# First version of a fused graph-aggregation and top-2 expert layer, with five hand-synchronised engine programs and rolled group loops

A Trainium2 kernel in raw Bass, reviewed for correctness before it was run.

## The reference

~~~python
import numpy as np
import jax
import jax.numpy as jnp
def _softmax(x, axis=-1):
    return jax.nn.softmax(x, axis=axis)
def _gelu(x):
    return jax.nn.gelu(x, approximate=True)
def _silu(x):
    return jax.nn.silu(x)
def _sigmoid(x):
    return jax.nn.sigmoid(x)
def _layernorm(x, axis=-1, eps=1e-05):
    m = jnp.mean(x, axis=axis, keepdims=True)
    v = jnp.var(x, axis=axis, keepdims=True)
    return (x - m) / jnp.sqrt(v + eps)
def _scatter_add(tgt, idx, src, axis=0):
    return tgt.at[idx].add(src)
def _segment_sum(src, seg, n):
    return jax.ops.segment_sum(src, seg, n)
kernel_name = 'mk_adj_ffn_d1_adj_r2_ceec9e'
def setup_inputs(seed: int=0):
    np.random.seed(seed)
    _w = jnp.asarray
    def _rec_inputs():
        import jax
        import jax.numpy as jnp
        _gk = jax.random.key(seed)
        x = -0.0005207 + 1.001 * jax.random.normal(jax.random.fold_in(_gk, 1), (8192, 128), jnp.float32)
        _a = jax.random.bernoulli(jax.random.fold_in(_gk, 2), 0.00195312, (8192, 8192))
        _a = jnp.logical_or(_a, jnp.swapaxes(_a, -1, -2))
        _a = jnp.logical_or(_a, jnp.eye(8192, dtype=bool))
        _af = _a.astype(jnp.float32)
        _af = _af * jax.random.uniform(jax.random.fold_in(_gk, 3), (8192, 8192), jnp.float32, 0.05, 2.05)
        adj = _af
        return (x, adj)
    x, adj = _rec_inputs()
    def _L0_gnn_setup():
        import jax, jax.numpy as jnp
        import numpy as np
        N = 4096
        D = 128
        CUTOFF = 1.0
        MU = 1.0
        SIGMA = 0.5
        def sensitivity(r, mu, sigma):
            return jnp.exp(-(1.0 / r - 1.0 / mu) ** 2 / (2.0 * sigma * sigma))
        key = jax.random.key(seed)
        k_z, k_d, k_w = jax.random.split(key, 3)
        z = jax.random.normal(k_z, (N, D), dtype=jnp.float32)
        dist_matrix = jax.random.uniform(k_d, (N, N), dtype=jnp.float32) * 2.0 + 0.05
        W = jax.random.normal(k_w, (D, D), dtype=jnp.float32)
        B = jnp.zeros((D,), dtype=jnp.float32)
        return {'z': z, 'dist_matrix': dist_matrix, 'W': W, 'B': B}
    _L0_gnn_all = _L0_gnn_setup()
    _L0_gnn_in = {k: v for k, v in _L0_gnn_all.items() if k in ('W', 'B')}
    del _L0_gnn_all
    def _L0_ffn_setup():
        import jax, jax.numpy as jnp
        import numpy as np
        B, S, H, F, E, K = (8, 2048, 128, 256, 16, 2)
        EPS = 1e-05
        key = jax.random.key(seed)
        ks = jax.random.split(key, 9)
        sc = 0.02
        return {'x': jax.random.normal(ks[0], (B, S, H), dtype=jnp.float32), 'gate_w': jax.random.normal(ks[1], (H, E), dtype=jnp.float32) * sc, 'gate_b': jnp.zeros((E,), dtype=jnp.float32), 'w1': jax.random.normal(ks[2], (E, H, F), dtype=jnp.float32) * sc, 'b1': jnp.zeros((E, F), dtype=jnp.float32), 'w2': jax.random.normal(ks[3], (E, F, H), dtype=jnp.float32) * sc, 'b2': jnp.zeros((E, H), dtype=jnp.float32), 'gamma': jnp.ones((H,), dtype=jnp.float32), 'beta': jnp.zeros((H,), dtype=jnp.float32)}
    _L0_ffn_all = _L0_ffn_setup()
    _L0_ffn_in = {k: v for k, v in _L0_ffn_all.items() if k in ('gate_w', 'gate_b', 'w1', 'b1', 'w2', 'b2', 'gamma', 'beta')}
    del _L0_ffn_all
    return {'x': x, 'adj': adj, 'L0_gnn_W': _L0_gnn_in['W'], 'L0_gnn_B': _L0_gnn_in['B'], 'L0_ffn_gate_w': _L0_ffn_in['gate_w'], 'L0_ffn_gate_b': _L0_ffn_in['gate_b'], 'L0_ffn_w1': _L0_ffn_in['w1'], 'L0_ffn_b1': _L0_ffn_in['b1'], 'L0_ffn_w2': _L0_ffn_in['w2'], 'L0_ffn_b2': _L0_ffn_in['b2'], 'L0_ffn_gamma': _L0_ffn_in['gamma'], 'L0_ffn_beta': _L0_ffn_in['beta']}
def reference(x, adj, L0_gnn_W, L0_gnn_B, L0_ffn_gate_w, L0_ffn_gate_b, L0_ffn_w1, L0_ffn_b1, L0_ffn_w2, L0_ffn_b2, L0_ffn_gamma, L0_ffn_beta):
    import jax
    import jax.numpy as jnp
    def _L0_gnn_ref(z, dist_matrix, W, B):
        import jax, jax.numpy as jnp
        import numpy as np
        N = 4096
        D = 128
        CUTOFF = 1.0
        MU = 1.0
        SIGMA = 0.5
        def sensitivity(r, mu, sigma):
            return jnp.exp(-(1.0 / r - 1.0 / mu) ** 2 / (2.0 * sigma * sigma))
        msg = z @ W + B
        sens = sensitivity(dist_matrix, MU, SIGMA)
        weights = jnp.where(dist_matrix < CUTOFF, sens, 0.0)
        return weights @ msg
    def _L0_ffn_ref(x, gate_w, gate_b, w1, b1, w2, b2, gamma, beta):
        import jax, jax.numpy as jnp
        import numpy as np
        B, S, H, F, E, K = (8, 2048, 128, 256, 16, 2)
        EPS = 1e-05
        gate_logits = x @ gate_w + gate_b
        topk_vals, topk_idx = jax.lax.top_k(gate_logits, K)
        topk_w = jax.nn.softmax(topk_vals, axis=-1)
        h = jax.nn.relu(jnp.einsum('bsh,ehf->bsef', x, w1) + b1)
        expert_out = jnp.einsum('bsef,efh->bseh', h, w2) + b2
        sel = jnp.take_along_axis(expert_out, topk_idx[:, :, :, None], axis=2)
        moe = jnp.sum(topk_w[..., None] * sel, axis=2)
        y = x + moe
        mu = jnp.mean(y, axis=-1, keepdims=True)
        var = jnp.var(y, axis=-1, keepdims=True)
        return (y - mu) / jnp.sqrt(var + EPS) * gamma + beta
    x = x + _L0_gnn_ref(_layernorm(x, axis=-1), adj, L0_gnn_W, L0_gnn_B)
    x = x + _L0_ffn_ref(_layernorm(x, axis=-1)[None], L0_ffn_gate_w, L0_ffn_gate_b, L0_ffn_w1, L0_ffn_b1, L0_ffn_w2, L0_ffn_b2, L0_ffn_gamma, L0_ffn_beta)[0]
    return x
_drawn_inputs = setup_inputs
def setup_inputs(seed=0):
    import zlib
    import numpy as np
    out = dict(_drawn_inputs(seed))
    spreads = {'L0_gnn_B': (0.0, 0.335),
     'L0_ffn_gate_b': (0.0, 0.8),
     'L0_ffn_b1': (0.0, 2.0),
     'L0_ffn_b2': (0.0, 2.0),
     'L0_ffn_gamma': (1.0, 0.6),
     'L0_ffn_beta': (0.0, 0.8)}
    factors = {'L0_ffn_gate_w': 8.0, 'L0_ffn_w1': 8.0, 'L0_ffn_w2': 8.0}
    for name, (base, spread) in spreads.items():
        noise = np.random.default_rng([zlib.crc32(name.encode()), seed]).standard_normal(out[name].shape)
        drawn = base * np.exp(spread * noise) if base else spread * noise
        out[name] = jnp.asarray(drawn.astype(out[name].dtype))
    for name, factor in factors.items():
        out[name] = (out[name] * factor).astype(out[name].dtype)
    return out
~~~

## The kernel

A first version; none has passed the check yet.

The kernel computes both residual layers in one launch. A setup loop normalises all of x and keeps the messages in SBUF. A main loop then takes 512 rows at a time, streams their adjacency through a four-slot ring, turns it into weights by mask, Ln, Exp and a quadratic, transposes on the tensor engine and accumulates against the messages.
Each group then runs layer norm, gating, sixteen experts and the closing norm before its store. Inside the loops every cross-engine order is a counting semaphore whose threshold is written in terms of the loop index, and dependent vector steps are chained through one counter, `vec`.

~~~python
import concourse.bass as bass
from concourse import mybir
from contextlib import ExitStack
F32 = mybir.dt.float32
I32 = mybir.dt.int32
U32 = mybir.dt.uint32
ALU = mybir.AluOpType
ACT = mybir.ActivationFunctionType
P = 128
EPS = 1e-5
TINY = 1e-18
RSQRT_BITS = 1597463007.0
RSQRT_STEPS = 3
def gnn_moe_kernel(nc, x, adj, gnn_w, gnn_b, gate_w, gate_b, w1, b1, w2, b2, gamma, beta, out):
    N, D = x.shape
    E, _, F = w1.shape
    FT = F // P
    TB = 4
    ROWS = TB * P
    GROUPS = N // ROWS
    JC = 1024
    CHUNKS = N // JC
    RING = 4
    PAIRS = JC // (2 * P)
    PPG = CHUNKS * PAIRS
    WSLOTS = 4
    HALF = TB // 2
    adj_v = adj.rearrange("(g b p) j -> p g b j", b=TB, p=P)
    out_v = out.rearrange("(g b p) d -> p g b d", b=TB, p=P)
    x_v = x.rearrange("(t p) d -> p t d", p=P)
    ctx = ExitStack()
    with ctx:
        def sb(name, shape, dt=F32):
            return ctx.enter_context(nc.sbuf_tensor(name, shape, dt))
        def sem(name):
            return ctx.enter_context(nc.semaphore(name))
        chunk = sb("chunk", [P, RING, TB, JC])
        wT = sb("wT", [P, WSLOTS, 2 * ROWS])
        msg = sb("msg", [P, N // P, D])
        xs = sb("xs", [P, N // P, D])
        w1s = sb("w1s", [P, E, F])
        w2s = sb("w2s", [P, E, FT, D])
        b1s = sb("b1s", [P, E, FT])
        b2s = sb("b2s", [E, D])
        gws = sb("gws", [P, E])
        wgs = sb("wgs", [P, D])
        bg_bc = sb("bg_bc", [P, D])
        gb_bc = sb("gb_bc", [P, E])
        gamma_bc = sb("gamma_bc", [P, D])
        beta_bc = sb("beta_bc", [P, D])
        ident = sb("ident", [P, P])
        tiny = sb("tiny", [P, 1])
        minus2 = sb("minus2", [P, 1])
        carrier = sb("carrier", [1, 2])
        iota_e = sb("iota_e", [P, E])
        accT = sb("accT", [P, ROWS])
        x1 = sb("x1", [P, TB, D])
        y = sb("y", [P, TB, D])
        yT = sb("yT", [P, ROWS])
        h = sb("h", [P, 2, FT, ROWS])
        fin = sb("fin", [P, TB, D])
        stats = sb("stats", [P, TB, 6])
        mv = sb("mv", [P, TB, 2])
        var = sb("var", [P, TB])
        rstd = sb("rstd", [P, TB])
        nt = sb("nt", [P, TB])
        logits = sb("logits", [P, TB, E])
        top8 = sb("top8", [P, TB, 8])
        idx8 = sb("idx8", [P, TB, 8], U32)
        idxf = sb("idxf", [P, TB, 2])
        dv = sb("dv", [P, TB])
        ed = sb("ed", [P, TB])
        p1 = sb("p1", [P, TB])
        p2 = sb("p2", [P, TB])
        ga = sb("ga", [P, TB, E])
        gates = sb("gates", [P, TB, E])
        gatesT = sb("gatesT", [E, ROWS])
        tp = [ctx.enter_context(nc.psum_tensor(f"tp{i}", [P, 2 * ROWS], F32)) for i in range(2)]
        acc = ctx.enter_context(nc.psum_tensor("acc", [P, ROWS], F32))
        yp = [ctx.enter_context(nc.psum_tensor(f"yp{i}", [P, ROWS], F32)) for i in range(2)]
        misc = ctx.enter_context(nc.psum_tensor("misc", [P, ROWS], F32))
        loaded = [sem(f"chunk_loaded{i}") for i in range(RING)]
        weights_in = sem("weights_in")
        x_in = sem("x_in")
        masked = sem("masked")
        logged = sem("logged")
        inverted = sem("inverted")
        squared = sem("squared")
        turned = sem("turned")
        weighted = sem("weighted")
        added = sem("added")
        accT_out = sem("accT_out")
        ident_zero = sem("ident_zero")
        const_ok = sem("const_ok")
        vec = sem("vector_step")
        sca = sem("scalar_step")
        ln_ready = sem("ln_ready")
        misc_full = sem("misc_full")
        misc_read = sem("misc_read")
        hid_full = sem("hid_full")
        hid_act0 = sem("hid_act0")
        hid_act1 = sem("hid_act1")
        y_full = sem("y_full")
        y_read = sem("y_read")
        diff_ready = sem("diff_ready")
        exp_ready = sem("exp_ready")
        fin_ready = sem("fin_ready")
        stored = sem("stored")
        fin_free = sem("fin_free")
        block = ctx.enter_context(nc.Block())
        W_DMAS = 11
        CONSTS = 5
        MISC = 5
        SETUP_MISC = 2
        @block.sync
        def _(sp):
            sp.dma_start(xs[:, :, :], x_v).then_inc(x_in, 16)
            def load(g, c):
                sp.dma_start(chunk[:, c % RING, :, :],
                             adj_v[:, g, :, c * JC:(c + 1) * JC]).then_inc(loaded[c % RING], 16)
            for dst, src in ((wgs[:, :], gnn_w), (gws[:, :], gate_w),
                             (w1s[:, :, :], w1.rearrange("e h f -> h e f")),
                             (w2s[:, :, :, :], w2.rearrange("e (t f) h -> f e t h", t=FT)),
                             (b2s[:, :], b2),
                             (bg_bc[:, :], gnn_b.rearrange("(a d) -> a d", a=1).partition_broadcast(P)),
                             (gb_bc[:, :], gate_b.rearrange("(a d) -> a d", a=1).partition_broadcast(P)),
                             (gamma_bc[:, :], gamma.rearrange("(a d) -> a d", a=1).partition_broadcast(P)),
                             (beta_bc[:, :], beta.rearrange("(a d) -> a d", a=1).partition_broadcast(P))):
                sp.dma_start(dst, src).then_inc(weights_in, 16)
            for t in range(FT):
                with nc.allow_non_contiguous_dma(reason="one word per partition, once"):
                    sp.dma_start(b1s[:, :, t:t + 1],
                                 b1[:, t * P:(t + 1) * P].rearrange("e (f a) -> f e a", a=1)).then_inc(weights_in, 16)
            for c in range(RING):
                load(0, c)
            def group(g, last):
                for c in range(CHUNKS):
                    if last and c + RING >= CHUNKS:
                        break
                    sp.wait_ge(turned, (g * CHUNKS + c + 1) * PAIRS)
                    n = c + RING
                    load(g + n // CHUNKS, n % CHUNKS)
            with sp.Fori(0, GROUPS - 1) as g:
                group(g, False)
            group(GROUPS - 1, True)
        @block.gpsimd
        def _(pool):
            pool.memset(ident[:, :], 0.0).then_inc(ident_zero, 1)
            pool.memset(tiny[:, :], TINY).then_inc(const_ok, 1)
            pool.iota(iota_e[:, :], pattern=[[1, E]], base=0, channel_multiplier=0,
                      allow_small_or_imprecise_dtypes=True).then_inc(const_ok, 1)
            pool.wait_ge(ident_zero, 1)
            pool.affine_select(out=ident[:, :], in_=ident[:, :], compare_op=ALU.not_equal, fill=1.0,
                               base=0, pattern=[[-1, P]], channel_multiplier=1).then_inc(const_ok, 1)
            pool.sem_inc(fin_free, 1)
            with pool.Fori(0, GROUPS) as g:
                pool.wait_ge(fin_ready, g + 1)
                pool.dma_start(out_v[:, g, :, :], fin[:, :, :]).then_inc(stored, 16)
                pool.wait_ge(stored, (g + 1) * 16)
                pool.sem_inc(fin_free, 1)
            pool.wait_ge(stored, GROUPS * 16)
        @block.scalar
        def _(act):
            act.preload_act_table_set("natural_log_exp_and_others")
            act.sem_inc(weighted, 2)
            act.wait_ge(const_ok, CONSTS)
            def half(c, hb):
                return chunk[:, c % RING, hb * HALF:(hb + 1) * HALF, :]
            def log_half(g, c, hb):
                act.wait_ge(masked, (g * CHUNKS + c) * 2 + hb + 1)
                act.activation(half(c, hb), half(c, hb), ACT.Ln, bias=tiny[:, 0:1]).then_inc(logged, 1)
            def invert_half(g, c, hb):
                act.wait_ge(logged, (g * CHUNKS + c) * 2 + hb + 1)
                act.activation(half(c, hb), half(c, hb), ACT.Exp, scale=-1.0).then_inc(inverted, 1)
            def weigh(g, m):
                act.wait_ge(turned, g * PPG + m + 1)
                act.wait_ge(added, g * PPG + m + 1)
                act.activation(wT[:, m % WSLOTS, :], tp[m % 2][:, :], ACT.Exp, bias=minus2[:, 0:1],
                               scale=-2.0).then_inc(weighted, 1)
            def group(g, last):
                for c in range(CHUNKS):
                    n = c + 2
                    ahead = [lambda: log_half(g + n // CHUNKS, n % CHUNKS, 0),
                             lambda: log_half(g + n // CHUNKS, n % CHUNKS, 1),
                             lambda: invert_half(g + n // CHUNKS, n % CHUNKS, 0),
                             lambda: invert_half(g + n // CHUNKS, n % CHUNKS, 1)]
                    for k in range(PAIRS):
                        weigh(g, c * PAIRS + k)
                        if not (last and n >= CHUNKS):
                            ahead[k]()
                act.wait_ge(diff_ready, g + 1)
                act.activation(ed[:, :], dv[:, :], ACT.Exp).then_inc(exp_ready, 1)
                for e in range(E):
                    act.wait_ge(hid_full, g * E + e + 1)
                    act.wait_ge(y_full, g * E + e + 1)
                    act.activation(h[:, e % 2, 0, :], tp[e % 2][:, 0:ROWS], ACT.Relu,
                                   bias=b1s[:, e, 0:1]).then_inc(hid_act0, 1)
            for c in range(2):
                for hb in range(2):
                    log_half(0, c, hb)
                for hb in range(2):
                    invert_half(0, c, hb)
            with act.Fori(0, GROUPS - 1) as g:
                group(g, False)
            group(GROUPS - 1, True)
        @block.vector
        def _(dve):
            steps = [0]
            def plain_next():
                dve.tensor_copy(carrier[0:1, 1:2], carrier[0:1, 0:1])
            def link(ins, base, plain=False):
                steps[0] += 1
                ins.then_inc(vec, 1)
                dve.wait_ge(vec, base + steps[0])
                if plain:
                    plain_next()
            def half(c, hb):
                return chunk[:, c % RING, hb * HALF:(hb + 1) * HALF, :]
            def mask_half(g, c, hb):
                if hb == 0:
                    dve.wait_ge(loaded[c % RING], (g * (CHUNKS // RING) + c // RING + 1) * 16)
                dve.scalar_tensor_tensor(out=half(c, hb), in0=half(c, hb), scalar=1.0, in1=half(c, hb),
                                         op0=ALU.is_lt, op1=ALU.mult).then_inc(masked, 1)
            def square_half(g, c, hb):
                dve.wait_ge(inverted, (g * CHUNKS + c) * 2 + hb + 1)
                dve.scalar_tensor_tensor(out=half(c, hb), in0=half(c, hb), scalar=2.0, in1=half(c, hb),
                                         op0=ALU.subtract, op1=ALU.mult).then_inc(squared, 1)
            def rows_norm(src, dst, base, last_inc=None):
                for b in range(TB):
                    ins = dve.bn_stats(stats[:, b, :], src[:, b, :])
                link(ins, base, plain=True)
                for b in range(TB):
                    ins = dve.bn_aggr(mv[:, b, :], stats[:, b, :])
                link(ins, base)
                link(dve.tensor_scalar(var[:, :], mv[:, :, 1], EPS, None, ALU.add), base)
                link(dve.tensor_scalar(rstd[:, :].bitcast(I32), var[:, :].bitcast(I32), -0.5, RSQRT_BITS,
                                       ALU.mult, ALU.add), base)
                for _ in range(RSQRT_STEPS):
                    link(dve.tensor_tensor(nt[:, :], rstd[:, :], rstd[:, :], ALU.mult), base)
                    link(dve.tensor_tensor(nt[:, :], nt[:, :], var[:, :], ALU.mult), base)
                    link(dve.tensor_scalar(nt[:, :], nt[:, :], -0.5, 1.5, ALU.mult, ALU.add), base)
                    link(dve.tensor_tensor(rstd[:, :], rstd[:, :], nt[:, :], ALU.mult), base)
                for b in range(TB):
                    ins = dve.tensor_scalar(dst[:, b, :], src[:, b, :], mv[:, b, 0:1], rstd[:, b:b + 1],
                                            ALU.subtract, ALU.mult)
                if last_inc is None:
                    link(ins, base)
                else:
                    ins.then_inc(last_inc, 1)
            dve.memset(minus2[:, :], -2.0).then_inc(const_ok, 1)
            dve.memset(carrier[:, :], 0.0).then_inc(const_ok, 1)
            dve.wait_ge(const_ok, CONSTS)
            dve.wait_ge(x_in, 16)
            dve.wait_ge(weights_in, W_DMAS * 16)
            dve.sem_inc(misc_read, 1)
            SETUP_STEPS = 4 + 4 * RSQRT_STEPS
            with dve.Fori(0, GROUPS) as g:
                base = g * SETUP_STEPS
                steps[0] = 0
                rows_norm(xs[:, bass.ds(g * TB, TB), :], y, base, ln_ready)
                dve.wait_ge(misc_full, g * SETUP_MISC + 1)
                dve.tensor_copy(yT[:, :], misc[:, :]).then_inc(misc_read, 1)
                dve.wait_ge(misc_full, g * SETUP_MISC + 2)
                for b in range(TB):
                    ins = dve.tensor_tensor(msg[:, bass.ds(g * TB + b, 1), :].rearrange("p a d -> p (a d)"),
                                            misc[:, b * D:(b + 1) * D], bg_bc[:, :], ALU.add)
                ins.then_inc(misc_read, 1)
            for c in range(3):
                for hb in range(2):
                    mask_half(0, c, hb)
            for hb in range(2):
                square_half(0, 0, hb)
            SETUP_ALL = GROUPS * SETUP_STEPS
            POST_STEPS = 2 * (3 + 4 * RSQRT_STEPS) + 1 + 14
            def group(g, last):
                base = SETUP_ALL + g * POST_STEPS
                steps[0] = 0
                for c in range(CHUNKS):
                    for hb in range(2):
                        if not (last and c + 1 >= CHUNKS):
                            square_half(g + (c + 1) // CHUNKS, (c + 1) % CHUNKS, hb)
                    for hb in range(2):
                        if not (last and c + 3 >= CHUNKS):
                            mask_half(g + (c + 3) // CHUNKS, (c + 3) % CHUNKS, hb)
                results = SETUP_MISC * GROUPS + g * MISC
                dve.wait_ge(added, (g + 1) * PPG + WSLOTS)
                dve.tensor_copy(accT[:, :], acc[:, :]).then_inc(accT_out, 1)
                dve.wait_ge(misc_full, results + 1)
                dve.tensor_tensor(x1[:, :, :], misc[:, :].rearrange("p (b d) -> p b d", b=TB),
                                  xs[:, bass.ds(g * TB, TB), :], ALU.add).then_inc(misc_read, 1)
                dve.wait_ge(misc_read, 1 + results + 1)
                rows_norm(x1, y, base, ln_ready)
                dve.wait_ge(misc_full, results + 2)
                dve.tensor_copy(yT[:, :], misc[:, :]).then_inc(misc_read, 1)
                dve.wait_ge(misc_full, results + 3)
                for b in range(TB):
                    ins = dve.tensor_tensor(logits[:, b, :], misc[:, b * E:(b + 1) * E], gb_bc[:, :], ALU.add)
                ins.then_inc(misc_read, 1)
                dve.wait_ge(misc_read, 1 + results + 3)
                plain_next()
                for b in range(TB):
                    ins = dve.max(top8[:, b, :], logits[:, b, :])
                link(ins, base, plain=True)
                for b in range(TB):
                    ins = dve.max_index(idx8[:, b, :], top8[:, b, :], logits[:, b, :])
                link(ins, base)
                dve.tensor_tensor(dv[:, :], top8[:, :, 1], top8[:, :, 0], ALU.subtract).then_inc(diff_ready, 1)
                link(dve.tensor_copy(idxf[:, :, :], idx8[:, :, 0:2]), base)
                dve.wait_ge(exp_ready, g + 1)
                link(dve.tensor_scalar(p1[:, :], ed[:, :], 1.0, None, ALU.add), base)
                link(dve.reciprocal(p1[:, :], p1[:, :]), base)
                link(dve.tensor_tensor(p2[:, :], ed[:, :], p1[:, :], ALU.mult), base)
                for b in range(TB):
                    dve.tensor_scalar(ga[:, b, :], iota_e[:, :], idxf[:, b, 0:1], p1[:, b:b + 1],
                                      ALU.is_equal, ALU.mult)
                    ins = dve.tensor_scalar(gates[:, b, :], iota_e[:, :], idxf[:, b, 1:2], p2[:, b:b + 1],
                                            ALU.is_equal, ALU.mult)
                link(ins, base)
                dve.tensor_tensor(gates[:, :, :], gates[:, :, :], ga[:, :, :], ALU.add).then_inc(ln_ready, 1)
                dve.wait_ge(misc_full, results + 4)
                dve.tensor_copy(gatesT[:, :], misc[0:E, :]).then_inc(misc_read, 1)
                dve.wait_ge(misc_full, results + 5)
                dve.tensor_tensor(y[:, :, :], y[:, :, :], misc[:, :].rearrange("p (b d) -> p b d", b=TB),
                                  ALU.add).then_inc(misc_read, 1)
                dve.wait_ge(misc_read, 1 + results + 5)
                def combine(e):
                    dve.wait_ge(y_full, g * E + e + 1 + 2)
                    dve.wait_ge(y_read, g * E + e + 2)
                    for b in range(TB):
                        ins = dve.scalar_tensor_tensor(out=y[:, b, :], in0=yp[e % 2][:, b * D:(b + 1) * D],
                                                       scalar=gates[:, b, e:e + 1], in1=y[:, b, :],
                                                       op0=ALU.mult, op1=ALU.add)
                    ins.then_inc(y_read, 1)
                for e in range(E):
                    dve.wait_ge(hid_full, g * E + e + 1)
                    dve.wait_ge(y_full, g * E + e + 1)
                    dve.tensor_scalar(h[:, e % 2, 1, :], tp[e % 2][:, ROWS:2 * ROWS], b1s[:, e, 1:2], 0.0,
                                      ALU.add, ALU.max).then_inc(hid_act1, 1)
                    if e:
                        combine(e - 1)
                combine(E - 1)
                dve.wait_ge(y_read, (g + 1) * E + 2)
                rows_norm(y, y, base)
                def wide(t):
                    return t[:, :].unsqueeze(1).to_broadcast([P, TB, D])
                link(dve.tensor_tensor(y[:, :, :], y[:, :, :], wide(gamma_bc), ALU.mult), base)
                link(dve.tensor_tensor(y[:, :, :], y[:, :, :], wide(beta_bc), ALU.add), base)
                dve.wait_ge(fin_free, g + 1)
                dve.tensor_tensor(fin[:, :, :], y[:, :, :], x1[:, :, :], ALU.add).then_inc(fin_ready, 1)
                print("steps", steps[0], POST_STEPS)
            dve.sem_inc(y_read, 2)
            with dve.Fori(0, GROUPS - 1) as g:
                group(g, False)
            group(GROUPS - 1, True)
        @block.tensor
        def _(pe):
            pe.sem_inc(added, WSLOTS)
            pe.sem_inc(y_full, 2)
            pe.wait_ge(const_ok, CONSTS)
            pe.wait_ge(weights_in, W_DMAS * 16)
            def turn_rows(src):
                for b in range(TB):
                    ins = pe.transpose(misc[0:src.shape[2], b * P:(b + 1) * P], src[:, b, :], ident[:, :])
                ins.then_inc(misc_full, 1)
            with pe.Fori(0, GROUPS) as g:
                pe.wait_ge(ln_ready, g + 1)
                turn_rows(y)
                pe.wait_ge(misc_read, 1 + g * SETUP_MISC + 1)
                for b in range(TB):
                    ins = pe.matmul(misc[:, b * D:(b + 1) * D], yT[:, b * P:(b + 1) * P], wgs[:, :],
                                    start=True, stop=True)
                ins.then_inc(misc_full, 1)
                pe.wait_ge(misc_read, 1 + g * SETUP_MISC + 2)
            def group(g, last):
                def products(m):
                    pe.wait_ge(weighted, g * PPG + m + 1 + 2)
                    for k in range(2):
                        n = 2 * m + k
                        ins = pe.matmul(acc[:, :], msg[:, n, :], wT[:, m % WSLOTS, k * ROWS:(k + 1) * ROWS],
                                        start=(n == 0), stop=(n == 2 * PPG - 1))
                    ins.then_inc(added, 1)
                for m in range(PPG):
                    c, k = divmod(m, PAIRS)
                    if k == 0:
                        pe.wait_ge(squared, (g * CHUNKS + c + 1) * 2)
                    pe.wait_ge(weighted, g * PPG + m + 1)
                    for t in range(2):
                        for b in range(TB):
                            j = (2 * k + t) * P
                            ins = pe.transpose(tp[m % 2][:, t * ROWS + b * P:t * ROWS + (b + 1) * P],
                                               chunk[:, c % RING, b, j:j + P], ident[:, :])
                    ins.then_inc(turned, 1)
                    if m:
                        products(m - 1)
                products(PPG - 1)
                results = 1 + SETUP_MISC * GROUPS + g * MISC
                pe.wait_ge(misc_read, results)
                pe.wait_ge(accT_out, g + 1)
                for b in range(TB):
                    ins = pe.transpose(misc[:, b * P:(b + 1) * P], accT[:, b * P:(b + 1) * P], ident[:, :])
                ins.then_inc(misc_full, 1)
                pe.wait_ge(ln_ready, GROUPS + 2 * g + 1)
                turn_rows(y)
                pe.wait_ge(misc_read, results + 2)
                for b in range(TB):
                    ins = pe.matmul(misc[:, b * E:(b + 1) * E], yT[:, b * P:(b + 1) * P], gws[:, :],
                                    start=True, stop=True)
                ins.then_inc(misc_full, 1)
                def hidden(e):
                    for t in range(FT):
                        ins = pe.matmul(tp[e % 2][:, t * ROWS:(t + 1) * ROWS], w1s[:, e, t * P:(t + 1) * P],
                                        yT[:, :], start=True, stop=True)
                    ins.then_inc(hid_full, 1)
                def output(e):
                    pe.wait_ge(hid_act0, g * E + e + 1)
                    pe.wait_ge(hid_act1, g * E + e + 1)
                    pe.wait_ge(y_read, g * E + e + 1)
                    for b in range(TB):
                        for t in range(FT):
                            ins = pe.matmul(yp[e % 2][:, b * D:(b + 1) * D], h[:, e % 2, t, b * P:(b + 1) * P],
                                            w2s[:, e, t, :], start=(t == 0), stop=(t == FT - 1))
                    ins.then_inc(y_full, 1)
                hidden(0)
                pe.wait_ge(ln_ready, GROUPS + 2 * g + 2)
                turn_rows(gates)
                pe.wait_ge(misc_read, results + 4)
                for b in range(TB):
                    ins = pe.matmul(misc[:, b * D:(b + 1) * D], gatesT[:, b * P:(b + 1) * P], b2s[:, :],
                                    start=True, stop=True)
                ins.then_inc(misc_full, 1)
                for e in range(1, E):
                    hidden(e)
                    output(e - 1)
                output(E - 1)
            with pe.Fori(0, GROUPS - 1) as g:
                group(g, False)
            group(GROUPS - 1, True)
_INS = ['x', 'adj', 'L0_gnn_W', 'L0_gnn_B', 'L0_ffn_gate_w', 'L0_ffn_gate_b', 'L0_ffn_w1', 'L0_ffn_b1',
        'L0_ffn_w2', 'L0_ffn_b2', 'L0_ffn_gamma', 'L0_ffn_beta']
_OUTS = [((8192, 128), 'float32')]
def kernel(**inputs):
    import numpy as _np
    import concourse.bacc as _bacc
    from concourse import mybir as _mybir
    from concourse.bass_utils import run_bass_kernel_spmd as _run
    nc = _bacc.Bacc("TRN2", target_bir_lowering=False, num_devices=1)
    arrays, args = {}, []
    for name in _INS:
        a = _np.ascontiguousarray(inputs[name])
        arrays[f"in_{name}_dram"] = a
        args.append(nc.dram_tensor(f"in_{name}_dram", a.shape, _mybir.dt.from_np(a.dtype), kind="ExternalInput").ap())
    for i, (shape, dtype) in enumerate(_OUTS):
        dt = _mybir.dt.from_np(_np.dtype(dtype))
        args.append(nc.dram_tensor(f"out_{i}_dram", shape, dt, kind="ExternalOutput").ap())
    gnn_moe_kernel(nc, *args)
    r = _run(nc, [arrays], core_ids=[0])
    got = tuple(r.results[0][f"out_{i}_dram"] for i in range(len(_OUTS)))
    return got[0]
~~~

## The check

The check is the build for the chip, then a run in the instruction-level simulator with its race detector on. The run must end, and the outputs must be finite and agree with the reference within bounds. The ways it can end:

A. it passes
B. a data race: two accesses to the same memory (SBUF, PSUM or DRAM) that nothing orders, a PSUM bank conflict among them
C. a semaphore race: a wait that different increments can meet, or an increment or clear that is not ordered with a wait and can change what the wait sees
D. deadlock or hang: instructions wait on each other for ever, whether the build finds the cycle, the simulator stops, or the run times out
E. NaN or inf turns up in an output or on the way
F. wrong values: finite, but they differ from the reference by more than the check allows
G. a read of memory that was never written or still holds another tile's data, or an access out of bounds
H. the build refuses the kernel: no space, an operand or instruction that the hardware rules do not allow, or a check of the builder such as low-precision accumulation
I. the chip stops the program with an error

## The review, before the run

Constants: GROUPS 16, CHUNKS 8, PAIRS 4, PPG 32, E 16, RSQRT_STEPS 3.

**Vector self-chain (`vec`), least trusted.** `link` adds one to `vec` and waits for `base + steps[0]`. Since `steps[0]` restarts at 0 in each trip, `base` must advance by exactly the number of links in a trip.

- `rows_norm` links bn_stats, bn_aggr, var and the bit trick (4), then 4 per Newton step (12). That is 16, plus one more when `last_inc` is None.
- Setup: 16 links per trip, and `SETUP_STEPS = 4 + 4 * RSQRT_STEPS` = 16. Exact, so `vec` ends at 256 = `SETUP_ALL`.
- Main group: the first norm gives 16. Then max, max_index, the idxf copy, p1 add, reciprocal, p2 and gates give 7. The closing norm gives 17, and gamma and beta give 2. The total is 42.
- `POST_STEPS = 2 * (3 + 4 * RSQRT_STEPS) + 1 + 14` = 45.

Group 0 waits for 257 to 298 and passes. Group 1 has base 256 + 45 = 301. Its first link, after bn_stats on x1, raises `vec` to 299 and waits for 302. Only the vector engine increments `vec`, and it is the engine waiting, so the three missing counts never come. The tensor engine then stops at `pe.wait_ge(ln_ready, GROUPS + 2 * g + 1)`, ACT at `diff_ready`, Pool at `fin_ready`, and SP at a later `turned`. The `print("steps", steps[0], POST_STEPS)` would show 42 against 45, but nothing asserts equality.

**Does anything fail earlier, in the build, setup or group 0?**

- SBUF: chunk 64 KiB, wT 16, msg 32, xs 32, w1s 16, w2s 16, h 8, six 2 KiB tiles and about 4.6 KiB of small ones come to about 200 KiB. The Trainium skill's "SBUF — State Buffer" page leaves about 208 usable.
- PSUM: tp 4 banks, acc 1, yp 2, misc 1, exactly 8. No matmul output exceeds 512 fp32 columns.
- Setup counts: 9 + 2 weight DMAs match `W_DMAS`. Three Pool and two vector increments match `CONSTS`.
- Ring: SP reloads slot c%4 only after `turned` covers that chunk. `loaded` reaches (2g + c//4 + 1)·16, matching `mask_half`. Mask, Ln, Exp and square pass through `masked`, `logged`, `inverted` and `squared`.
- tp: the offset of 2 on `weighted` means pair m is transposed only after weigh(m−2). For `hidden(e)`, output(e−2) has already waited on both `hid_act` semaphores.
- wT: the offset of 4 on `added` means slot m%4 is rewritten only after products(m−4).
- acc: `accT_out` precedes the next group's matmuls.
- misc: two handoffs per setup trip and five per group on both `misc_full` and `misc_read`. All thresholds agree.
- h and yp: the `y_full` and `y_read` offsets of 2 give two-slot reuse. The expert loop has no cycle: h(e) needs output(e−2), and output(e) needs combine(e−2).
- b1s on ACT is ordered through `hid_full`, because the tensor engine has waited on `weights_in`.
- Same-engine read-after-write on DVE, which the Trainium skill's "VectorE: DVE Perf Modes" page says needs a semaphore, is covered by links, self-waits or, for `y` and `gates` handed over by `ln_ready`, the waits on `misc_full`. `carrier` is memset and waited on.
- Look-ahead at group ends: ACT prepares chunks 0 and 1 of g+1 at c = 6 and 7. DVE masks 0 to 2 at c = 5 to 7. Both are skipped correctly in the last group.

**Numerics.** Masked entries give 1/1e-18 = 1e18. The quadratic is about 1e36, finite in fp32, and the final Exp gives 0. Edges give exp(−2(1/r−1)²), as the reference does. Three Newton steps suffice for the reciprocal root. Top-2 softmax through exp(v2−v1) is right, and the residuals match.

Remaining doubt is in builder details such as the shape from `partition_broadcast`, and in what the race detector demands before group 1.

Chances: A 2%, B 4%, C 2%, D 83%, E 1%, F 1%, G 1%, H 5%, I 1%.

Forecast: D.

## The result

The version deadlocked.

~~~text
DeadlockException: Deadlock detected!
simulate(): machine quiescent with 19 timeline(s) still parked — deadlock:
  core 0 I-1147: parked on SemWait { wait: SyncWait { sync_type: semaphore, id: 116, ant_name: Some("vector_step"), wait_mode: sem_ge_reg, wait_value: None, wait_reg: Some("DVE_tmp_1144") }, receive_overhead_ns: 7 }
  core 0 I-1148: parked on DeviceAcquire { device: Engine { engine: DVE, component: WAIT_STAGE }, role: OTHER, parts: DeviceParts { mask: 65535, mode: 0 } }
  core 0 I-1149: parked on DeviceAcquire { device: Engine { engine: DVE, component: WAIT_STAGE }, role: OTHER, parts: DeviceParts { mask: 65535, mode: 0 } }
  core 0 I-1150: parked on DeviceAcquire { device: Engine { engine: DVE, component: WAIT_STAGE }, role: OTHER, parts: DeviceParts { mask: 65535, mode: 0 } }
  core 0 I-1151: parked on DeviceAcquire { device: Engine { engine: DVE, component: WAIT_STAGE }, role: OTHER, parts: DeviceParts { mask: 65535, mode: 0 } }
  core 0 I-1153: parked on DeviceAcquire { device: Engine { engine: DVE, component: WAIT_STAGE }, role: OTHER, parts: DeviceParts { mask: 65535, mode: 0 } }
  core 0 I-2440: parked on DeviceAcquire { device: Engine { engine: PE, component: WAIT_STAGE }, role: OTHER, parts: DeviceParts { mask: 65535, mode: 0 } }
  core 0 I-2440: parked on SemWait { wait: SyncWait { sync_type: semaphore, id: 118, ant_name: Some("ln_ready"), wait_mode: sem_ge_reg, wait_value: None, wait_reg: Some("PE_tmp_2437") }, receive_overhead_ns: 29 }
  core 0 I-2441: parked on DeviceAcquire { device: Engine { engine: PE, component: WAIT_STAGE }, role: OTHER, parts: DeviceParts { mask: 65535, mode: 0 } }
  core 0 I-2442: parked on DeviceAcquire { device: Engine { engine: PE, component: WAIT_STAGE }, role: OTHER, parts: DeviceParts { mask: 65535, mode: 0 } }
  core 0 I-2443: parked on DeviceAcquire { device: Engine { engine: PE, component: WAIT_STAGE }, role: OTHER, parts: DeviceParts { mask: 65535, mode: 0 } }
  core 0 I-2445: parked on DeviceAcquire { device: Engine { engine: PE, component: WAIT_STAGE }, role: OTHER, parts: DeviceParts { mask: 65535, mode: 0 } }
  core 0 I-3352: parked on SemWait { wait: SyncWait { sync_type: semaphore, id: 110, ant_name: Some("turned"), wait_mode: sem_ge_reg, wait_value: None, wait_reg: Some("SP_tmp_77") }, receive_overhead_ns: 0 }
  core 0 I-3368: parked on SemWait { wait: SyncWait { sync_type: semaphore, id: 128, ant_name: Some("fin_ready"), wait_mode: sem_ge_reg, wait_value: None, wait_reg: Some("Pool_tmp_184") }, receive_overhead_ns: 8 }
[cut]
~~~

## The repair

A later version passed the same check. Against the failing version:

~~~diff
--- before.py
+++ after.py
@@ -271,7 +271,7 @@
             for hb in range(2):
                 square_half(0, 0, hb)
             SETUP_ALL = GROUPS * SETUP_STEPS
-            POST_STEPS = 2 * (3 + 4 * RSQRT_STEPS) + 1 + 14
+            POST_STEPS = 2 * SETUP_STEPS + 1 + 9
             def group(g, last):
                 base = SETUP_ALL + g * POST_STEPS
                 steps[0] = 0
@@ -347,7 +347,7 @@
                 link(dve.tensor_tensor(y[:, :, :], y[:, :, :], wide(beta_bc), ALU.add), base)
                 dve.wait_ge(fin_free, g + 1)
                 dve.tensor_tensor(fin[:, :, :], y[:, :, :], x1[:, :, :], ALU.add).then_inc(fin_ready, 1)
-                print("steps", steps[0], POST_STEPS)
+                assert steps[0] == POST_STEPS
             dve.sem_inc(y_read, 2)
             with dve.Fori(0, GROUPS - 1) as g:
                 group(g, False)
~~~

## Which parts matter

Each of these was run through the same check:

- only the part of the repair at lines 274 to 274 (from `POST_STEPS = 2 * (3 + 4 * RSQRT_STEPS) + 1 + 14`) of the failing version: passed the check
- only the part of the repair at lines 350 to 350 (from `print("steps", steps[0], POST_STEPS)`) of the failing version: was refused by the build ("AssertionError:  /   line 455, in kernel: gnn_moe_kernel(nc, *args) /   line 206, in gnn_moe_kernel: @block.vector")

## Why

**The fault.** Dependent vector steps are chained through one counter. Each `link` does `ins.then_inc(vec, 1)` and then `dve.wait_ge(vec, base + steps[0])`. Because `steps[0]` starts at 0 at the top of the traced body, which every trip repeats, the next trip's `base` must have grown by exactly the number of links in one trip. In the main loop it grows by the hand-written `POST_STEPS = 2 * (3 + 4 * RSQRT_STEPS) + 1 + 14`, which is 45 with `RSQRT_STEPS = 3`.

**The real count.** `rows_norm` links 4 + 4·3 = 16 times, plus once more when `last_inc` is None.
- First norm, on x1: 16.
- Gating (max, max_index, index copy, p1 add, reciprocal, p2, gates): 7.
- Closing norm: 17.
- Gamma and beta: 2.

The total is 42. The old formula took each norm one too low (15) and the other links five too high (14 for 9), a net of three too many.

**How the message comes about.** The setup loop links 16 times per trip and uses `SETUP_STEPS` = 16, so `vec` is 256 when the main loop begins.

Trip 0 has base 256, waits for 257 to 298, and passes. Trip 1 has base 256 + 45 = 301. Its first link follows the bn_stats on x1, raises `vec` to 299 and waits for 302.

`vec` is incremented only inside `link`, on the vector engine. In code order the next increments stand after this wait in the same stream. The vector engine therefore blocks itself, and no cycle between engines is needed.

The other engines stop behind it:
- PE, in the same trip, has handed over the transposed sums for x1 and waits for `ln_ready` ≥ 16 + 2·1 + 1 = 19. The count is 18, because the increment to 19 ends the norm that never finishes.
- Pool waits for `fin_ready` ≥ 2. That increment stands at the end of the vector engine's trip.
- SP passes its trip-1 waits, since PE has turned all 64 pairs of groups 0 and 1. It then waits for `turned` ≥ 68 at the start of trip 2.

The tool shows these four engines on `vector_step`, `ln_ready`, `fin_ready` and `turned`. By the code, ACT waits on `diff_ready`, but no entry for it is printed before the cut.

**The repair.** `POST_STEPS = 2 * SETUP_STEPS + 1 + 9` is 42, equal to the links of one trip. Every trip then starts at the true count. This is a cure: the waits still demand each step's own increment, and that line alone passed the check.

The line `assert steps[0] == POST_STEPS` changes no instruction. Alone it was refused with an AssertionError, so the traced count is not 45. With the new constant the full repair passed, so the count is 42. It guards against the mistake coming back and does not repair it.

**What is not settled.** The log prints register names instead of threshold values, and names no trip. Trip 1 and the numbers 299 and 302 come from the count above. The register-held thresholds fit a rolled loop. The setup loop is ruled out as the place because its count matches and the repair leaves it untouched. The output of the old `print` is not shown.

## On a chip

It would very probably hang a chip too: the code asks for counts that only the blocked engine could add, and the Trainium skill's "Debugging Trainium Hangs" page lists unsatisfiable semaphore waits as a cause of kernel hangs. No run on a chip is shown.

## The review in hindsight

The review was right in both letter and cause. The deciding step was to count the links of one trip of the main group, 16 + 7 + 17 + 2 = 42, and set them against `POST_STEPS` = 45. It did not rest on the formula looking detailed.

Carrying the counter into trip 1 gave a wait for 302 at a count of 299. Noting that only the waiting engine increments `vec` turned a mismatch into a certain deadlock.

Doing the same count for setup (16 against 16) mattered as well, because it placed the stop in the main loop. The parked engines it predicted for PE, Pool and SP match the log; its prediction for ACT cannot be checked in what is printed. The remark that `print` would show the two numbers but nothing asserts equality names the very guard that the repair adds.

## What to carry to other kernels

When a semaphore threshold in a rolled loop is a per-trip constant times the index plus a running step, count the increments of one trip and compare them with the constant. Trip 0 multiplies the constant by zero, so an error in it can show in trip 1 at the earliest. A constant that is too large can starve the wait, and if the waiting engine is the only one that increments and the missing counts stand after the wait, it blocks itself. Assert the traced count against the constant while building: here that line alone made the build refuse the faulty version.
